# A change to a kernel

A Trainium2 kernel in raw Bass. Each change is traced through the code before it is run; then its result is given, and at the end why.

## The inputs

From the reference program:

~~~python
kernel_name = 'mk_recurrent_d1_jaxref_r4_57a778'
~~~

The reference program's inputs, by name, type and shape:

~~~text
L0_attn_x: float32 [16, 512, 256]
L0_attn_ln0_w: float32 [256]
L0_attn_ln0_b: float32 [256]
L0_attn_ln1_w: float32 [256]
L0_attn_ln1_b: float32 [256]
L0_attn_ln2_w: float32 [256]
L0_attn_ln2_b: float32 [256]
L0_attn_time_decay: float32 [256]
L0_attn_time_first: float32 [256]
L0_attn_tmk: float32 [256]
L0_attn_tmv: float32 [256]
L0_attn_tmr: float32 [256]
L0_attn_Wk: float32 [256, 256]
L0_attn_Wv: float32 [256, 256]
L0_attn_Wr: float32 [256, 256]
L0_attn_Wo: float32 [256, 256]
L0_attn_cmk: float32 [256]
L0_attn_cmr: float32 [256]
L0_attn_Wfk: float32 [1024, 256]
L0_attn_Wfr: float32 [256, 256]
L0_attn_Wfv: float32 [256, 1024]
L0_ffn_Wg: float32 [256, 8]
L0_ffn_W1: float32 [8, 256, 512]
L0_ffn_W2: float32 [8, 512, 256]
~~~

## The kernel

This version passes the check below. Parts that the changes do not touch are left out, as marked.

~~~python
from contextlib import ExitStack
import concourse.bass as bass
from concourse import mybir
F32 = mybir.dt.float32
I32 = mybir.dt.int32
F32R = mybir.dt.float32r
ALU = mybir.AluOpType
ACT = mybir.ActivationFunctionType
AX_X = mybir.AxisListType.X
ds = bass.ds
P = 128
ROUTER_ROUNDS = 3
BIT_ROUND = 4
SELECT_ROUND = BIT_ROUND + 7
# ... lines 15 to 21 stand in the diff
        self.eng, self.sem, self.per_run, self.run, self.waited = eng, sem, per_run, run, waited
        self.k = 0
    def then(self, ins):
        ins.then_inc(self.sem, 1)
        self.k += 1
        return self.k
    def wait(self, k=None):
        self.eng.wait_ge(self.sem, self.run * self.per_run + (self.k if k is None else k))
        if not isinstance(self.run, int):
            self.eng.sem_inc(self.waited)
    def end(self):
        assert self.k == self.per_run, (self.k, self.per_run)
def rwkv_times_moe(nc, x, xT, vec, ln0_w, ln0_b, WkT, WvT, WrT, WoT, WfkT, WfrT, WfvT, Wg, W1, W2,
                   consts, tile_iota, token_ids, pad_rows, sorted_list, xs_rows, out):
    T, C = x.shape
    SEQ = 512
    NB = T // SEQ
    CH = C // P
    J = SEQ // P
# ... lines 41 to 43 left out
    E, _, F = W1.shape
# ... lines 45 to 47 left out
    NT = sorted_list.shape[0] // P
    NCH = NTILE // J
    LT = NTILE // (NB - LIST_ROUND)
    assert CH == 2 and J == 4 and E * NCH == P and NT >= NTILE + E - 1 and NT % RING == 0
    assert NB == 4 * (ROUTER_ROUNDS + 1) and BIT_ROUND == ROUTER_ROUNDS + 1 and NTILE % LT == 0
    with ExitStack() as ctx:
# ... lines 54 to 57 left out
        s_ring = sb("s_ring", [P, 4 * J * C])
# ... lines 59 to 63 left out
        w0_bc = sb("w0_bc", [P, C])
        b0_bc = sb("b0_bc", [P, C])
# ... lines 66 to 77 left out
        mv1 = sb("mv1", [P, J, 2])
# ... lines 79 to 84 left out
        mix_hi, mix_lo = (sb(n, [P, CH, SEQ], F32R) for n in ("mix_hi", "mix_lo"))
# ... lines 86 to 89 left out
        def part(n):
            at[0] += n
            assert at[0] <= ARENA
            return arena[:, at[0] - n:at[0]]
        first_dead = at[0]
        mixA = part(3 * CH * SEQ).rearrange("p (m c t) -> p m c t", m=3, c=CH)
        kvs = part(3 * CH * SEQ).rearrange("p (m c t) -> p m c t", m=3, c=CH)
        E1 = part(CH * SEQ).rearrange("p (c t) -> p c t", c=CH)
        E2 = part(CH * SEQ).rearrange("p (c t) -> p c t", c=CH)
# ... lines 99 to 112 stand in the diff
        wk, wv, wr, wo, wfr = (part(CH * C).rearrange("p (k n) -> p k n", k=CH) for _ in range(5))
        wfk = kf2.rearrange("p h t -> p (h t)")[:, 0:CH * HID].rearrange("p (k n) -> p k n", k=CH)
        wfv = part(HC * C).rearrange("p (k n) -> p k n", k=HC)
        DESK = 10240
        desk = sb("desk", [P, DESK])
        xa = [desk[:, i * 1024:(i + 1) * 1024].rearrange("p (j c) -> p j c", j=J) for i in range(2)]
        xta = [desk[:, 2048 + i * 1024:3072 + i * 1024].rearrange("p (k t) -> p k t", k=CH) for i in range(2)]
        ra = 4096
        NE = NTILE * E
# ... lines 122 to 126 left out
        logits, probs, work, pexp, selT, oneT, win, mask8 = (routing() for _ in range(8))
# ... lines 128 to 145 left out
        rows = ring(2 * C, RING)
        xn_t = ring(C, 2)
        xnT = [a.rearrange("p (k t) -> p k t", k=CH) for a in ring(C, 2)]
        w1_t = [a.rearrange("p (k f) -> p k f", k=CH) for a in ring(CH * F, 2)]
        hT_t = [a.rearrange("p (f t) -> p f t", f=FK) for a in ring(F, 2)]
        th_t = ring(C, 2)
        out_t = ring(C, RING)
        list_sb = sb("list_sb", [P, NT, 4], I32)
        row_idx = [sb(f"row_idx{i}", [P, 1], I32) for i in range(RING)]
        s_idx = sb("s_idx", [P, RING], I32)
        out_idx = [sb(f"out_idx{i}", [P, 1], I32) for i in range(RING)]
        info_t = [sb(f"info_t{i}", [P, 4]) for i in range(RING)]
        psT = ctx.enter_context(nc.psum_tensor("psT", [P, 2, 512], F32))
        psM = ctx.enter_context(nc.psum_tensor("psM", [P, 3, 512], F32))
        psKV = ctx.enter_context(nc.psum_tensor("psKV", [P, 2, 512], F32))
        psR = ctx.enter_context(nc.psum_tensor("psR", [P, 512], F32))
        names = """waited params_in ident_in consts_in xa_in0 xa_in1 xta_in0 xta_in1 weights_in proj_w_in wg_in halved
# ... lines 163 to 169 stand in the diff
        kf_done relu_done sq_done fr_done sigf_done kv_done s_done s_mult rstd1_step rstd2_step
        rows_zeroed idx_ready s_idx_ready info_ready xn_done turned mlp_in_ready h_done gelu_done y_done tanh_done
        combine_step combined""".split()
        names += [f"{n}{i}" for n in ("gathered", "s_gathered") for i in range(RING)] + [f"rows_out{i}" for i in range(RING)]
        S = {n: sem(n) for n in names}
        def tile_row(b):
            return s_ring[:, ds((b & 3) * (J * C), J * C)]
        def wait_run(eng, s, value):
# ... lines 178 to 183 stand in the diff
        y_ps = [psM[:, 2, 0:C], psR[:, 0:C]]
        def steps(eng, step, first=-3):
            for t in range(first, RING):
                step(t, t % RING, t // RING)
            with eng.Fori(1, NT // RING - 1) as g:
                for i in range(RING):
                    step(RING * g + i, i, g)
            for t in range(NT - RING, NT):
# ... lines 192 to 194 left out
        def _(sp):
            def load_tokens(n):
                if n >= 2:
                    sp.wait_ge(S["a_stats"], n - 1)
                sp.dma_start(xa[n % 2], xrows[:, n * J:(n + 1) * J, :]).then_inc(S[f"xa_in{n % 2}"], 16)
            def load_channels(n):
                if n >= 2:
                    sp.wait_ge(S["logits_done"], n - 1)
                sp.dma_start(xta[n % 2], xT_k[:, :, n * SEQ:(n + 1) * SEQ]).then_inc(S[f"xta_in{n % 2}"], 16)
            def load_weights(ready, *pairs):
                for w_sb, w_dram in pairs:
                    sp.dma_start(w_sb, w_dram.rearrange("(k p) n -> p k n", p=P)).then_inc(S[ready], 16)
            def load_x(b):
                sp.dma_start(x_in, xrows[:, ds(b * J, J), :]).then_inc(S["x_in"], 16)
            def copy_x(b):
                sp.dma_start(xs_store[:, ds(b * J, J), 0:C], xrows[:, ds(b * J, J), :]).then_inc(S["x_out"], 16)
            def x_free(b):
                wait_run(sp, S["embedded"], b)
            def store_s(b):
                wait_run(sp, S["s_done"], b + 1)
                sp.dma_start(xs_store[:, ds(b * J, J), C:2 * C],
                             tile_row(b).rearrange("p (j c) -> p j c", j=J)).then_inc(S["s_out"], 16)
            load_tokens(0)
            sp.dma_start(x_in, xrows[:, 0:J, :]).then_inc(S["x_in"], 16)
            load_tokens(1)
            sp.dma_start(cst[:], consts[:, 0:5 * P].rearrange("p (i q) -> p i q", i=5)).then_inc(S["ident_in"], 16)
            sp.dma_start(wg_sb.rearrange("p (k e) -> p k e", k=CH),
                         Wg.rearrange("(k p) e -> p k e", p=P)).then_inc(S["wg_in"], 16)
            sp.dma_start(vecs[:], vec.rearrange("(c p) n -> p c n", p=P)).then_inc(S["params_in"], 16)
            sp.dma_start(w0_bc[:], ln0_w.partition_broadcast(P)).then_inc(S["params_in"], 16)
            sp.dma_start(b0_bc[:], ln0_b.partition_broadcast(P)).then_inc(S["params_in"], 16)
# ... lines 226 to 231 left out
            load_weights("weights_in", (wo, WoT), (wfv, WfvT), (wfk, WfkT), (wfr, WfrT))
            sp.dma_start(erev, consts[:, 5 * P:5 * P + E]).then_inc(S["consts_in"], 16)
            sp.dma_start(iota_sb[0:1, :], tile_iota).then_inc(S["consts_in"], 16)
            sp.dma_start(ids_sb, token_ids).then_inc(S["consts_in"], 16)
            sp.dma_start(sorted_list, pad_rows).then_inc(S["pads_out"], 16)
            x_free(1)
            load_x(1)
            for n in (4, 5):
# ... lines 240 to 260 stand in the diff
                             W2[e].rearrange("(k p) f -> p k f", p=P)).then_inc(S["w2_in"], 16)
            store_s(NB - 3)
            for b in range(NB - 5, NB):
                copy_x(b)
            sp.wait_ge(S["list_scattered"], 16 * NTILE)
            sp.dma_start(list_sb[:].rearrange("p n w -> p (n w)"),
                         sorted_list.rearrange("(p n) w -> p (n w)", p=P)).then_inc(S["list_in"], 16)
            sp.wait_ge(S["att_done"], CH * NB)
            for e in range(E):
                sp.dma_start(w1_sb.rearrange("p (e k f) -> p e k f", e=E, k=CH)[:, e],
                             W1[e].rearrange("(k p) f -> p k f", p=P)).then_inc(S["w1_in"], 16)
            store_s(NB - 2)
            store_s(NB - 1)
        @block.gpsimd
        def _(pool):
            pool.memset(minus_half[:], -0.5).then_inc(S["pool_const"], 1)
            pool.wait_ge(S["pool_const"], 1)
            mv = mvA.rearrange("p (n s) -> p n s", s=2)
            sv = small.rearrange("p (k n) -> p k n", n=NTILE)
            def norm_scales(g, first, last):
                st = Steps(pool, S["pow_ready"], 8, g, S["waited"])
                n = slice(first * J, (last + 1) * J)
                mean, var, half = mv[:, n, 0], mv[:, n, 1], minus_half[:, n]
# ... lines 284 to 303 left out
            def add_to_list(b, half):
                wait_run(pool, S["list_cur"], b - (LIST_ROUND - 1))
                if isinstance(b, int) and b == LIST_ROUND:
# ... lines 307 to 309 left out
                                            info_cur[:, j, :], None).then_inc(S["list_scattered"], 16)
            def rstd(b, stats, mv, lnw, cf, step, ready):
                st = Steps(pool, S[step], 2, b, S["waited"])
                wait_run(pool, S[stats], b + 1)
                pool.tensor_scalar(lnw[:, 0], mv[:, :, 1], EPS, 1.0, ALU.add, ALU.mult)
                st.then(pool.tensor_scalar(lnw[:, 1], mv[:, :, 0], -1.0, 0.0, ALU.mult, ALU.add))
                st.wait()
                st.then(pool.tensor_tensor(cf[:, 0], lnw[:, 0], minus_half[:, 0:J], ALU.pow))
# ... lines 318 to 323 stand in the diff
                rstd(b, "ln2_stats", mv2, lnw2, cf2, "rstd2_step", "cf2_ready")
            def zero_rows():
                pool.wait_ge(S["att_done"], CH * NB)
# ... lines 327 to 342 stand in the diff
            for b in range(ROUTER_ROUNDS):
                round_(b)
                norm_scales(b + 2, 4 * b + 4, 4 * b + 7)
# ... lines 346 to 354 stand in the diff
                                        bass.IndirectOffsetOnAxis(row_idx[i][:, 0:1], axis=0),
                                        bounds_check=T - 1, oob_is_err=False).then_inc(S[f"gathered{i}"], 16)
            def gather_s(t):
                pool.wait_ge(S["s_idx_ready"], 1)
                pool.indirect_dma_start(rows[t][:, C:2 * C], None, xs_rows.rearrange("t (h c) -> (t h) c", h=2),
                                        bass.IndirectOffsetOnAxis(s_idx[:, t:t + 1], axis=0),
                                        bounds_check=2 * T - 1, oob_is_err=False).then_inc(S[f"s_gathered{t}"], 16)
            def scatter(t, i):
# ... lines 363 to 367 left out
            for t in range(RING):
                gather(t, t, slice(0, C), x[:, :])
            pool.wait_ge(S["x_out"], 16 * NB)
            pool.wait_ge(S["s_out"], 16 * NB)
            for t in range(RING):
                gather_s(t)
            with pool.Fori(0, NT // RING - 1) as g:
# ... lines 375 to 382 left out
        def _(act):
            act.wait_ge(S["params_in"], 48)
            act.activation(wneg[:], vecs[:, :, V["decay"]], ACT.Exp).then_inc(S["decay_exp"], 1)
            def norm0(b):
                wait_run(act, S["fetched"], b + 1)
                wait_run(act, S["x_in"], 16 * b + 16)
                for j in range(J):
                    ins = act.activation(x_in[:, j], x_in[:, j], ACT.Identity,
                                         scale=stats_cur[:, j, 0:1], bias=stats_cur[:, j, 1:2])
                ins.then_inc(S["x0_ready"], 1)
            def norm(b, cf, cf_ready, ready):
                wait_run(act, S[cf_ready], b + 1)
                xs = tile_row(b)
                for j in range(J):
                    ins = act.activation(hn[:, j], xs[:, j * C:(j + 1) * C], ACT.Identity,
                                         scale=cf[:, 0, j:j + 1], bias=cf[:, 1, j:j + 1])
                ins.then_inc(S[ready], 1)
            def affine(b, tr_done, w, bias, ready):
                wait_run(act, S[tr_done], b + 1)
                for c in range(CH):
                    act.activation(hT[:, c, 1:SEQ + 1], psT[:, c, :], ACT.Identity,
                                   scale=vecs[:, c, V[w]:V[w] + 1], bias=vecs[:, c, V[bias]:V[bias] + 1]
                                   ).then_inc(S[ready], 1)
            def norm1(b):
                if not (isinstance(b, int) and b < 2):
                    wait_run(act, S["tr2_done"], b - 1)
                norm(b, cf1, "cf1_ready", "hn1_ready")
            def affine1(b):
                if not (isinstance(b, int) and b < 2):
                    wait_run(act, S["mixr2_done"], b - 1)
                affine(b, "tr1_done", "ln1_w", "ln1_b", "h1_ready")
            def norm2(b):
                if not (isinstance(b, int) and b == NB - 1):
                    wait_run(act, S["tr1_done"], b + 2)
                norm(b, cf2, "cf2_ready", "hn2_ready")
            def affine2(b):
                if not (isinstance(b, int) and b == NB - 1):
                    wait_run(act, S["mix1_done"], 2 * b + 4)
                    wait_run(act, S["mixr1_done"], b + 2)
# ... lines 422 to 432 left out
            def exponents(b, c):
                wait_run(act, S["pre_done"], b * CH + (c + 1))
                act.activation(E2[:, c], qb[c], ACT.Relu, bias=wneg[:, c:c + 1]).then_inc(S["relu2_done"], 1)
            def exps(b):
                act.activation(E1, E1, ACT.Exp).then_inc(S["exp_done"], 1)
                wait_run(act, S["relu2_done"], b * CH + CH)
                act.activation(E2, E2, ACT.Exp, scale=-1.0).then_inc(S["exp_done"], 1)
            def logs(b):
                for c in range(CH):
                    wait_run(act, S["state_done"], b * CH + (c + 1))
                    act.activation(lb[c][:, 1:SEQ + 1], lb[c][:, 1:SEQ + 1], ACT.Ln).then_inc(S["log_done"], 1)
            def shares(b):
                for c in range(CH):
                    wait_run(act, S["gap_done"], b * CH + (c + 1))
                    act.activation(E1[:, c], qb[c], ACT.Tanh, scale=-0.5, bias=half_w[:, c:c + 1]
                                   ).then_inc(S["past_done"], 1)
                for c in range(CH):
                    act.activation(E2[:, c], qb[c], ACT.Tanh, scale=-0.5, bias=half_u[:, c:c + 1]
# ... lines 451 to 465 left out
                for u in range(2):
                    act.wait_ge(S["fr_done"], 2 * b + (u + 1))
                    act.activation(sigf[:, u * 512:(u + 1) * 512], psM[:, (HC + u) % 3, :],
                                   ACT.Tanh, scale=0.5).then_inc(S["sigf_done"], 1)
            def relus(b, *chunks):
                for h in chunks:
                    relu(b, h)
            def squares(b, *chunks):
# ... lines 474 to 482 stand in the diff
                        relus(b - 1, h)
                        squares(b - 1, h - 1)
                shares(b)
                if ffn:
                    relus(b - 1, 6, 7)
                    squares(b - 1, 5, 6, 7)
                if softmax:
                    act.wait_ge(S["route_exp_in"], 1)
                    act.activation(probs, logits, ACT.Exp).then_inc(S["route_exp_out"], 1)
                if ahead:
                    norm1(b + 1)
                if ffn:
# ... lines 495 to 502 stand in the diff
                    take_kvr(b + 1, 2, 4)
                affine2(b)
                for c in range(CH):
                    if ahead:
                        take_kvr(b + 1, 4 + c, 5 + c)
                        exponents(b + 1, c)
# ... lines 509 to 514 stand in the diff
            act.wait_ge(S["weights_in"], 16 * 4)
            act.activation(wfk_hi[:], wfk, ACT.Copy).then_inc(S["wfk_hi_done"], 1)
            take_kvr(0, 0, 2)
            norm0(1)
            take_kvr(0, 2, 4)
            exponents(0, 0)
            exponents(0, 1)
            exps(0)
            take_kvr(0, 4, 6)
            round_(0, ffn=False)
            with act.Fori(1, ROUTER_ROUNDS) as b:
                round_(b)
            round_(ROUTER_ROUNDS, softmax=True)
# ... lines 528 to 534 stand in the diff
                relus(NB - 1, h)
            sigmoid_fr(NB - 1)
            squares(NB - 1, HC - 2, HC - 1)
            def xn(t, i, g):
                act.wait_ge(S[f"gathered{i}"], g * 16 + 16)
                wait_run(act, S["info_ready"], t + 1)
                if not (isinstance(t, int) and t < 2):
                    wait_run(act, S["turned"], t - 1)
                nf = info_t[i]
                act.activation(xn_t[i % 2], rows[i][:, 0:C], ACT.Identity, scale=nf[:, 2:3], bias=nf[:, 3:4]
# ... lines 545 to 564 left out
            steps(act, step)
        @block.tensor
        def _(pe):
# ... lines 568 to 609 left out
            def turn(b, ready, done):
                wait_run(pe, S[ready], b + 1)
# ... lines 612 to 615 left out
            def turn1(b):
                if not (isinstance(b, int) and b < 2):
                    wait_run(pe, S["h2_ready"], CH * b - CH)
                turn(b, "hn1_ready", "tr1_done")
# ... lines 620 to 622 left out
            def project(b, *ms):
                for m in ms:
# ... lines 625 to 627 left out
                    else:
                        wait_run(pe, S["mixr1_done"], b + 1)
# ... lines 630 to 644 left out
            def project_out(b):
# ... lines 646 to 649 left out
                for j in range(J):
                    for c in range(CH):
                        ins = pe.matmul(psM[:, 1 + j // 2, (j % 2) * C:(j % 2 + 1) * C],
                                        att[:, c, j * P:(j + 1) * P], wo[:, c, :], start=(c == 0), stop=(c == CH - 1))
# ... lines 654 to 678 left out
            def receptance(b):
                wait_run(pe, S["mixr2_done"], b + 1)
                for u in range(2):
                    pe.wait_ge(S["relu_done"], b * HC + (HC + u - 2))
                    for j in (2 * u, 2 * u + 1):
                        for k in range(CH):
                            ins = pe.matmul(psM[:, (HC + u) % 3, (j % 2) * C:(j % 2 + 1) * C],
# ... lines 686 to 688 left out
            def channel_out(b, j):
# ... lines 690 to 693 left out
                for h in range(HC):
                    ins = pe.matmul(psKV[:, j // 2, (j % 2) * C:(j % 2 + 1) * C], kf2[:, h, j * P:(j + 1) * P],
                                    wfv[:, h, :], start=(h == 0), stop=(h == HC - 1))
                ins.then_inc(S["kv_done"], 1)
            def round_(b, extra, ffn=True, ahead=True):
                if ffn:
                    hidden(b - 1, extra, b)
                    receptance(b - 1)
                    channel_out(b - 1, 0)
                else:
                    extra(b, 0)
                if ahead:
                    turn1(b + 1)
                if ffn and ahead:
                    channel_out(b - 1, 1)
                project_out(b)
                if not ahead:
                    channel_out(b - 1, 1)
                extra(b, 1)
                if ahead:
                    project(b + 1, 0, 1)
                extra(b, 2)
                if ffn:
                    channel_out(b - 1, 2)
                turn2(b)
                if ahead:
                    project(b + 1, 2)
                if ffn:
                    channel_out(b - 1, 3)
                extra(b, 3)
# ... lines 724 to 733 left out
            round_(0, router_point, ffn=False)
            with pe.Fori(1, ROUTER_ROUNDS) as b:
                round_(b, router_point)
            round_(ROUTER_ROUNDS, softmax)
            with pe.Fori(BIT_ROUND, SELECT_ROUND) as b:
                round_(b, sum_bit)
            round_(SELECT_ROUND, route)
            with pe.Fori(LIST_ROUND, NB - 1) as b:
                round_(b, nothing)
            round_(NB - 1, nothing, ahead=False)
# ... lines 744 to 763 left out
            def mlp_out(t, i):
                src = expert_at[0:1, t:t + 1] if isinstance(t, int) else expert_at[0:1, ds(t, 1)]
                w = pe.value_load(src, min_val=0, max_val=(E - 1) * FK * C)
# ... lines 767 to 769 left out
                for f in range(FK):
                    ins = pe.matmul(y_ps[i % 2], hT_t[i % 2][:, f, :], w2_sb[:, ds(w + f * C, C)],
# ... lines 772 to 782 left out
            channel_out(NB - 1, 3)
            pe.wait_ge(S["w2_in"], 16 * E)
            pe.wait_ge(S["relu_done"], HC * NB)
            pe.wait_ge(S["sigf_done"], 2 * NB)
            mlp_in(0, 0)
            steps(pe, step, 0)
        @block.vector
        def _(v):
# ... lines 791 to 798 stand in the diff
                v.wait_ge(S["decay_exp"], 1)
                v.tensor_scalar(half_w[:], wneg[:], 0.5, None, ALU.mult)
                v.tensor_scalar(wneg[:], wneg[:], -1.0, None, ALU.mult)
# ... lines 802 to 808 stand in the diff
                v.tensor_tensor(wfk_lo[:], wfk, wfk_hi[:].bitcast(F32), ALU.subtract).then_inc(S["halved"], 1)
                v.wait_ge(S["halved"], 1)
            def router_weights():
                v.wait_ge(S["wg_mean"], 1)
                for k in range(CH):
                    ins = v.scalar_tensor_tensor(wgc[:, k * E:(k + 1) * E], psR[:, 0:E], -1.0 / C,
                                                 wg_sb[:, k * E:(k + 1) * E], ALU.mult, ALU.add)
                ins.then_inc(S["wg_ready"], 1)
# ... lines 817 to 840 left out
            over_e = lambda a: a.rearrange("p (t o) -> p t o", o=1).to_broadcast([P, NTILE, E])
            sm = lambda k: small[:, k * NTILE:(k + 1) * NTILE]
            def scores():
# ... lines 844 to 851 left out
                v.wait_ge(S["pow_ready"], 8 * (ROUTER_ROUNDS + 2))
                R.then(v.tensor_tensor(te(logits), te(logits), info[:, :, 2:3].to_broadcast([P, NTILE, E]), ALU.mult))
# ... lines 854 to 856 left out
                v.tensor_tensor(te(logits), te(logits), over_e(sm(6)), ALU.subtract).then_inc(S["route_exp_in"], 1)
# ... lines 858 to 872 left out
            t_f, bit, cand, kept, cnt = (tiny[:, k:k + 1] for k in range(5))
            def try_bit(b, point):
# ... lines 875 to 880 left out
                else:
                    wait_run(v, S["bit_summed"], (b - BIT_ROUND) * 4 + bits)
                    v.tensor_scalar(bit.bitcast(I32), bit.bitcast(I32), 1, None, ALU.logical_shift_right)
                    st.then(v.scalar_tensor_tensor(kept, psR[:, 0:1], float(CAP), cand, ALU.is_ge, ALU.mult))
                    st.wait()
                    st.then(v.tensor_tensor(t_f, t_f, kept, ALU.max))
# ... lines 887 to 901 left out
            def count_ties():
                v.wait_ge(S["bit_summed"], 30)
                v.wait_ge(S["bit_counted"], 30)
                R.then(v.scalar_tensor_tensor(kept, psR[:, 0:1], float(CAP), cand, ALU.is_ge, ALU.mult))
                R.wait()
                R.then(v.tensor_tensor(t_f, t_f, kept, ALU.max))
# ... lines 908 to 912 left out
                R.then(v.tensor_tensor_scan(win, ones[:, 0:1].to_broadcast([P, SEQ]), work, 0.0, ALU.mult, ALU.add))
            def select():
# ... lines 915 to 917 left out
                R.then(v.tensor_tensor(tiny[:, 8:9], tiny[:, 7:8], psR[:, 1:2], ALU.subtract))
# ... lines 919 to 923 left out
            def choose():
# ... lines 925 to 943 left out
                R.then(v.tensor_tensor(te(work), te(work),
                                       erev.rearrange("p (o e) -> p o e", o=1).to_broadcast([P, NTILE, E]), ALU.mult))
# ... lines 946 to 954 left out
            def place_tokens():
# ... lines 956 to 969 left out
                R.then(v.tensor_tensor(c8(4), c8(3), c8(2), ALU.subtract))
                R.wait()
                R.then(v.tensor_scalar(c8(5), c8(4), float(P), -1.0, ALU.mult, ALU.add))
                R.then(v.tensor_tensor(work, work, logits, ALU.subtract))
                R.wait()
                R.then(v.tensor_tensor(et(work), et(work), c8(5).rearrange("p (e o) -> p e o", o=1).to_broadcast([P, E, NTILE]),
# ... lines 976 to 994 left out
                R.then(v.tensor_tensor(tw3, iota_sb[0:1, :].rearrange("p (n o) -> p n o", o=1).to_broadcast([1, NT, E]),
                                       c8(3)[0:1, :].rearrange("p (o e) -> p o e", o=1).to_broadcast([1, NT, E]), ALU.is_ge))
# ... lines 997 to 1003 left out
            def list_part(b):
                n = b - LIST_ROUND
                if not (isinstance(b, int) and b == LIST_ROUND):
# ... lines 1007 to 1009 left out
                              info[:].rearrange("p t w -> p (t w)")[:, ds(n * (4 * LT), 4 * LT)].bitcast(I32)
                              ).then_inc(S["list_cur"], 1)
            def listing(b, point):
                if point == 0:
                    list_part(b)
            def fetch(b):
                if not (isinstance(b, int) and b == 0):
                    wait_run(v, S["x0_ready"], b)
# ... lines 1018 to 1027 stand in the diff
                    ins = v.bn_aggr(mv[:, j], bnst[:, j])
                ins.then_inc(S[ready], 1)
# ... lines 1030 to 1036 stand in the diff
                for c in range(CH):
                    v.wait_ge(S[ready], CH * b + (c + 1))
                    st.then(v.tensor_tensor(dmix[:, c], hT[:, c, 1:SEQ + 1], hT[:, c, 0:SEQ], ALU.subtract))
                for i, (dst, m, done) in enumerate(outs):
                    for c in range(CH):
                        if i == 0:
                            st.wait(c + 1)
                        ins = v.scalar_tensor_tensor(dst[:, c], dmix[:, c], vecs[:, c, V[m]:V[m] + 1],
                                                     hT[:, c, 0:SEQ], ALU.mult, ALU.add)
# ... lines 1046 to 1050 left out
            def mix1(b):
                if not (isinstance(b, int) and b < 2):
                    wait_run(v, S["mix2_done"], b - 1)
                mix(b, "h1_ready", "mix1_step", [(mixA[:, 0], "tmk", "mix1_done"), (mixA[:, 1], "tmv", "mix1_done"),
                                                 (mixA[:, 2], "tmr", "mixr1_done")])
            def mix2(b):
                mix(b, "h2_ready", "mix2_step", [(kx, "cmk", "mixk_done"), (mixB_r, "cmr", "mixr2_done")])
                for c in range(CH):
                    v.wait_ge(S["mixk_hi"], CH * b + (c + 1))
                    ins = v.tensor_tensor(mix_lo[:, c], kx[:, c], mix_hi[:, c].bitcast(F32), ALU.subtract)
                ins.then_inc(S["mix2_done"], 1)
            def wkv_start(b):
                st = Steps(v, S["wkv_step"], WKV_STEPS, b, S["waited"])
                for c in range(CH):
                    v.wait_ge(S["kvr_ready"], b * (3 * CH) + (c + 1))
                    st.then(v.tensor_tensor_scan(pp[c][:, 1:SEQ + 1], wneg[:, c:c + 1].to_broadcast([P, SEQ]),
                                                 kvs[:, 0, c, :], -1e38, ALU.add, ALU.max))
                for c in range(CH):
                    st.wait(1 + c)
                    st.then(v.tensor_tensor(qb[c], pp[c][:, 0:SEQ], kvs[:, 0, c, :], ALU.subtract))
                for c in range(CH):
                    st.wait(3 + c)
                    v.tensor_scalar(E1[:, c], qb[c], wneg[:, c:c + 1], 0.0, ALU.add, ALU.min).then_inc(S["pre_done"], 1)
            def wkv_state(b):
                v.wait_ge(S["exp_done"], 2 * b + 2)
                for c in range(CH):
                    v.tensor_tensor_scan(lb[c][:, 1:SEQ + 1], E1[:, c], E2[:, c], 0.0, ALU.mult, ALU.add
                                         ).then_inc(S["state_done"], 1)
            def wkv_gap(b):
                for c in range(CH):
                    wait_run(v, S["log_done"], b * CH + (c + 1))
                    v.tensor_tensor(qb[c], qb[c], lb[c][:, 0:SEQ], ALU.add).then_inc(S["gap_done"], 1)
            def wkv_mix(b):
                st = Steps(v, S["wkv_step"], WKV_STEPS, b, S["waited"])
# ... lines 1085 to 1117 stand in the diff
                for c in range(CH):
                    st.wait(sums[c])
                    v.scalar_tensor_tensor(att[:, c], r[:, c], 1.0, E2[:, c], ALU.add, ALU.mult
                                           ).then_inc(S["att_done"], 1)
# ... lines 1122 to 1136 stand in the diff
                else:
                    extra(b, 1)
                wkv_mix(b)
                if not (isinstance(b, int) and b < 2):
                    extra(b, 1)
            def residual1(b):
                st = Steps(v, S["ln2_step"], 1, b, S["waited"])
                v.wait_ge(S["o_done"], b + 1)
                xs = tile_row(b)
                v.tensor_tensor(xs, xs, psM[:, 1:3, :].rearrange("p b n -> p (b n)"), ALU.add).then_inc(S["x2_done"], 1)
                wait_run(v, S["x2_done"], b + 1)
                moments(b, mv2, st, "ln2_stats")
                st.end()
            def gate_out(b):
                v.wait_ge(S["kv_done"], J * b + J)
                v.wait_ge(S["sigf_done"], 2 * b + 2)
                v.scalar_tensor_tensor(sigf, sigf, 1.0, psKV[:].rearrange("p b n -> p (b n)"), ALU.add, ALU.mult
                                       ).then_inc(S["s_mult"], 1)
            def residual2(b):
# ... lines 1156 to 1162 stand in the diff
                    v.wait_ge(S["params_in"], 48)
                v.tensor_tensor(x_in, x_in, over_j(w0_bc), ALU.mult).then_inc(S["scaled0"], 1)
            def embed_shift(b):
                wait_run(v, S["scaled0"], b + 1)
                v.tensor_tensor(tile_row(b).rearrange("p (j c) -> p j c", j=J), x_in, over_j(b0_bc), ALU.add
                                ).then_inc(S["embedded"], 1)
            def index_of(t):
                return list_sb[:, t, 0:1] if isinstance(t, int) else list_sb[:, ds(t, 1), 0:1].rearrange("p n w -> p (n w)")
            def take_index(t, i):
# ... lines 1172 to 1183 left out
            def round_(b, extra, ffn=True, ahead=True, further=True):
                wkv(b, extra, ahead, further)
                if ahead:
                    mix1(b + 1)
                residual1(b)
                extra(b, 2)
                if ahead:
                    wkv_start(b + 1)
                else:
# ... lines 1193 to 1198 stand in the diff
            fetch(0)
            statistics(1, 1, 0)
            embed_scale(0)
            embed_shift(0)
            moments1(0)
            statistics(2, 0, 1)
            statistics(3, 1, 1)
            decay_parts()
            mix1(0)
            v.wait_ge(S["pow_ready"], 16)
            fetch(1)
            wkv_start(0)
# ... lines 1211 to 1218 stand in the diff
                round_(b, try_bit)
            round_(SELECT_ROUND, route)
            round_(LIST_ROUND, route)
            with v.Fori(LIST_ROUND + 1, NB - 2) as b:
                round_(b, listing)
            round_(NB - 2, listing, further=False)
            round_(NB - 1, listing, ahead=False, further=False)
            gate_out(NB - 2)
            residual2(NB - 2)
            def mlp_input(t, i):
# ... lines 1229 to 1234 left out
                v.tensor_copy(xnT[i % 2].rearrange("p k t -> p (k t)"), psT[:, i % 2, 0:C]
                              ).then_inc(S["mlp_in_ready"], 1)
            def combine(t, i, g):
# ... lines 1238 to 1243 left out
                st.then(v.scalar_tensor_tensor(out_t[i], y_ps[i % 2], info_t[i][:, 1:2],
                                               rows[i][:, C:2 * C], ALU.mult, ALU.mult))
# ... lines 1246 to 1248 left out
                v.tensor_tensor(out_t[i], th, rows[i][:, 0:C], ALU.add).then_inc(S["combined"], 1)
# ... lines 1250 to 1267 left out
            steps(v, step, 0)
def kernel(**inputs):
# ... lines 1270 to 1274 left out
    T, C = x.shape
    E = a["L0_ffn_Wg"].shape[1]
    names = dict(ln1_w="ln1_w", ln1_b="ln1_b", ln2_w="ln2_w", ln2_b="ln2_b", decay="time_decay",
                 first="time_first", tmk="tmk", tmv="tmv", tmr="tmr", cmk="cmk", cmr="cmr")
# ... lines 1279 to 1283 left out
    NT = T // P + E
# ... lines 1285 to 1301 left out
    args = [nc.dram_tensor(n, v.shape, mybir.dt.from_np(v.dtype), kind="ExternalInput").ap() for n, v in feeds.items()]
    args.append(nc.dram_tensor("sorted_list", (NT * P, 4), I32, kind="Internal").ap())
    args.append(nc.dram_tensor("xs_rows", (T, 2 * C), F32, kind="Internal").ap())
    args.append(nc.dram_tensor("out_0_dram", (T, C), F32, kind="ExternalOutput").ap())
# ... lines 1306 to 1308 left out
~~~

## The check

Each version is built for the chip and then run in the instruction-level simulator with its race detector on. The run must end, and the outputs must be finite and agree with the reference within bounds. A version can fail by a data race, a semaphore race, a deadlock, NaN or inf, wrong values, a read of memory that it has not written, or a refusal by the build. The simulator fills memory that was never written with NaN and refuses most reads of bytes that still belong to an earlier tile.

## Change 1, to the kernel above

~~~diff
--- before.py
+++ after.py
@@ -15,7 +15,7 @@
 LIST_ROUND = SELECT_ROUND + 1
 RING = 6
 R_PEXP, R_COUNTS, R_SEL, R_ONEHOT, R_KEPT, R_ALL = 9, 13, 18, 30, 31, 54
-WKV_STEPS = 16
+WKV_STEPS = 14
 PARAMS = ["ln1_w", "ln1_b", "ln2_w", "ln2_b", "decay", "first", "tmk", "tmv", "tmr", "cmk", "cmr"]
 class Steps:
     def __init__(self, eng, sem, per_run, run, waited):
@@ -99,14 +99,13 @@
         qb = [part(SEQ) for _ in range(CH)]
         pp = [part(SEQ + 1) for _ in range(CH)]
         lb = [part(SEQ + 1) for _ in range(CH)]
-        yy = [part(SEQ + 1) for _ in range(CH)]
+        x_in = part(J * C).rearrange("p (j c) -> p j c", j=J)
         att = part(CH * SEQ).rearrange("p (c t) -> p c t", c=CH)
         dmix = part(CH * SEQ).rearrange("p (c t) -> p c t", c=CH)
         kx = part(CH * SEQ).rearrange("p (c t) -> p c t", c=CH)
         hT = part(CH * (SEQ + 1)).rearrange("p (c t) -> p c t", c=CH)
         hn = part(J * C).rearrange("p (j c) -> p j c", j=J)
         moe_end = at[0]
-        x_in = part(J * C).rearrange("p (j c) -> p j c", j=J)
         mixB_r = part(CH * SEQ).rearrange("p (c t) -> p c t", c=CH)
         kf2 = part(HC * SEQ).rearrange("p (h t) -> p h t", h=HC)
         sigf = part(J * C)
@@ -163,7 +162,7 @@
         a_step a_stats logits_done logits_kept wg_mean wg_ready decay_exp pool_const columns_set
         var_ready pow_ready bit_step bit_counted bit_summed route_step route_pe route_exp_in route_exp_out
         probs_turned routed pads_out list_cur list_scattered list_in w1_in w2_in
-        x_in x_out s_out fetched x0_ready scaled0 embedded moments_step ln1_stats cf1_ready hn1_ready tr1_done
+        x_in x_out s_out fetched x0_ready scaled0 embedded moments_step moments_begun ln1_stats cf1_ready hn1_ready tr1_done
         h1_ready mix1_step mix1_done mixr1_done proj_done kvr_ready wkv_step pre_done relu2_done exp_done att_done o_done
         state_done log_done gap_done past_done now_done
         x2_done ln2_step ln2_stats cf2_ready hn2_ready tr2_done h2_ready mix2_step mixk_done mixk_hi wfk_hi_done mix2_done mixr2_done
@@ -178,6 +177,7 @@
             eng.wait_ge(s, value)
             if not isinstance(value, int):
                 eng.sem_inc(S["waited"])
+        over_j = lambda a: a[:].rearrange("p (o c) -> p o c", o=1).to_broadcast([P, J, C])
         xT_k = xT.rearrange("(k p) t -> p k t", p=P)
         xrows = x.rearrange("(n p) c -> p n c", p=P)
         xs_store = xs_rows.rearrange("(n p) c -> p n c", p=P)
@@ -240,21 +240,18 @@
                 load_tokens(n)
                 load_channels(n)
             for b in range(ROUTER_ROUNDS):
-                if b + 2 == 4:
-                    store_s(0)
-                    sp.wait_ge(S["s_out"], 16)
                 x_free(b + 2)
                 load_x(b + 2)
                 for n in range(4 * b + 6, min(4 * b + 10, NB)):
                     load_tokens(n)
                     load_channels(n)
-            store_s(1)
+            store_s(0)
             with sp.Fori(5, NB) as b:
                 x_free(b)
-                wait_run(sp, S["s_out"], (b - 3) * 16)
                 load_x(b)
-                store_s(b - 3)
+                store_s(b - 4)
                 copy_x(b - 5)
+            store_s(NB - 4)
             sp.wait_ge(S["routed"], 1)
             for e in range(E):
                 sp.dma_start(w2_sb.rearrange("p (e k f) -> p e k f", e=E, k=FK)[:, e],
@@ -318,6 +315,18 @@
                 st.wait()
                 pool.tensor_tensor(cf[:, 1], lnw[:, 1], cf[:, 0], ALU.mult).then_inc(S[ready], 1)
                 st.end()
+            def embed_scale(b):
+                wait_run(pool, S["x0_ready"], b + 1)
+                if not (isinstance(b, int) and b == 2):
+                    wait_run(pool, S["moments_begun"], b)
+                pool.tensor_tensor(x_in, x_in, over_j(w0_bc), ALU.mult).then_inc(S["scaled0"], 1)
+            def embed_shift(b):
+                wait_run(pool, S["scaled0"], b + 1)
+                wait_run(pool, S["mixr1_done"], b)
+                if not (isinstance(b, int) and b < 4):
+                    wait_run(pool, S["s_out"], (b - 3) * 16)
+                pool.tensor_tensor(tile_row(b).rearrange("p (j c) -> p j c", j=J), x_in, over_j(b0_bc), ALU.add
+                                   ).then_inc(S["embedded"], 1)
             def rstd1(b):
                 rstd(b, "ln1_stats", mv1, lnw1, cf1, "rstd1_step", "cf1_ready")
             def rstd2(b):
@@ -327,16 +336,24 @@
                 for i in range(RING):
                     ins = pool.memset(rows[i], 0.0)
                 ins.then_inc(S["rows_zeroed"], 1)
-            def round_(b, listing=False, ahead=True):
+            def round_(b, listing=False, ahead=True, further=True):
+                first = isinstance(b, int) and b == 0
                 if listing:
                     add_to_list(b, 0)
+                if further and not first:
+                    embed_scale(b + 2)
                 if ahead:
                     rstd1(b + 1)
                 if listing:
                     add_to_list(b, 1)
                 if not ahead:
                     zero_rows()
+                if further and not first:
+                    embed_shift(b + 2)
                 rstd2(b)
+                if first:
+                    embed_scale(b + 2)
+                    embed_shift(b + 2)
             norm_scales(0, 0, 0)
             rstd1(0)
             norm_scales(1, 1, 3)
@@ -346,9 +363,10 @@
             with pool.Fori(ROUTER_ROUNDS, LIST_ROUND) as b:
                 round_(b)
             round_(LIST_ROUND, listing=True)
-            with pool.Fori(LIST_ROUND + 1, NB - 1) as b:
+            with pool.Fori(LIST_ROUND + 1, NB - 2) as b:
                 round_(b, listing=True)
-            round_(NB - 1, listing=True, ahead=False)
+            round_(NB - 2, listing=True, further=False)
+            round_(NB - 1, listing=True, ahead=False, further=False)
             def gather(t, i, columns=slice(0, 2 * C), source=xs_rows[:, :]):
                 wait_run(pool, S["idx_ready"], t + 1)
                 pool.indirect_dma_start(rows[i][:, columns], None, source,
@@ -474,9 +492,12 @@
                 for h in chunks:
                     square(b, h)
             def round_(b, ffn=True, ahead=True, softmax=False, further=True):
+                first = isinstance(b, int) and b == 0
                 if ffn:
                     relus(b - 1, 0, 1)
                     squares(b - 1, 0)
+                if further and not first:
+                    norm0(b + 2)
                 logs(b)
                 if ffn:
                     for h in range(2, 6):
@@ -495,8 +516,6 @@
                     sigmoid_fr(b - 1)
                 if ahead:
                     affine1(b + 1)
-                    if further:
-                        norm0(b + 2)
                     take_kvr(b + 1, 0, 2)
                 norm2(b)
                 if ahead:
@@ -509,6 +528,8 @@
                     split_mix(b, c)
                 if ahead:
                     exps(b + 1)
+                if first:
+                    norm0(2)
             norm0(0)
             norm1(0)
             affine1(0)
@@ -528,7 +549,7 @@
             with act.Fori(BIT_ROUND, NB - 2) as b:
                 round_(b)
             round_(NB - 2, further=False)
-            round_(NB - 1, ahead=False)
+            round_(NB - 1, ahead=False, further=False)
             relus(NB - 1, 0, 1)
             for h in range(2, HC):
                 squares(NB - 1, h - 2)
@@ -791,8 +812,7 @@
             v.memset(hT[:, :, 0:1], 0.0)
             for c in range(CH):
                 v.memset(pp[c][:, 0:1], -1e38)
-                v.memset(lb[c][:, 0:1], 0.0)
-                ins = v.memset(yy[c][:, 0:1], 0.0)
+                ins = v.memset(lb[c][:, 0:1], 0.0)
             ins.then_inc(S["columns_set"], 1)
             v.wait_ge(S["columns_set"], 1)
             def decay_parts():
@@ -802,7 +822,7 @@
                 v.tensor_scalar(half_u[:], vecs[:, :, V["first"]], 0.5, None, ALU.mult)
             def prepare():
                 v.wait_ge(S["weights_in"], 16 * 4)
-                v.tensor_scalar(wo.rearrange("p k n -> p (k n)"), wo.rearrange("p k n -> p (k n)"), 0.125, None, ALU.mult)
+                v.tensor_scalar(wo.rearrange("p k n -> p (k n)"), wo.rearrange("p k n -> p (k n)"), 0.25, None, ALU.mult)
                 v.tensor_scalar(wfv.rearrange("p k n -> p (k n)"), wfv.rearrange("p k n -> p (k n)"), 0.5, None,
                                 ALU.mult)
                 v.wait_ge(S["wfk_hi_done"], 1)
@@ -1018,10 +1038,12 @@
                 v.tensor_copy(stats_cur[:].rearrange("p j s -> p (j s)"),
                               stats0[:].rearrange("p t s -> p (t s)")[:, ds(b * (2 * J), 2 * J)]
                               ).then_inc(S["fetched"], 1)
-            def moments(b, mv, st, ready):
+            def moments(b, mv, st, ready, begun=None):
                 xs = tile_row(b)
                 for j in range(J):
                     ins = v.bn_stats(bnst[:, j], xs[:, j * C:(j + 1) * C])
+                    if j == 0 and begun:
+                        ins.then_inc(S[begun], 1)
                 st.then(ins)
                 st.wait()
                 for j in range(J):
@@ -1030,7 +1052,7 @@
             def moments1(b):
                 st = Steps(v, S["moments_step"], 1, b, S["waited"])
                 wait_run(v, S["embedded"], b + 1)
-                moments(b, mv1, st, "ln1_stats")
+                moments(b, mv1, st, "ln1_stats", "moments_begun")
                 st.end()
             def mix(b, ready, step, outs):
                 st = Steps(v, S[step], CH, b, S["waited"])
@@ -1085,33 +1107,29 @@
                 st.k = 2 * CH
                 val, r = kvs[:, 1], kvs[:, 2]
                 v.wait_ge(S["kvr_ready"], b * (3 * CH) + 3 * CH)
-                kept, fresh = [], []
+                kept, steps = [], []
                 for c in range(CH):
                     wait_run(v, S["past_done"], b * CH + (c + 1))
                     kept.append(st.then(v.tensor_scalar(pp[c][:, 1:SEQ + 1], E1[:, c], -0.5, 0.5, ALU.mult, ALU.add)))
                 for c in range(CH):
                     st.wait(kept[c])
-                    fresh.append(st.then(v.scalar_tensor_tensor(E1[:, c], E1[:, c], 1.0, val[:, c], ALU.add, ALU.mult)))
-                means = []
-                for c in range(CH):
-                    st.wait(fresh[c])
-                    means.append(st.then(v.tensor_tensor_scan(yy[c][:, 1:SEQ + 1], pp[c][:, 1:SEQ + 1], E1[:, c],
-                                                              0.0, ALU.mult, ALU.add)))
-                news = []
-                for c in range(CH):
-                    st.wait(means[c])
-                    news.append(st.then(v.scalar_tensor_tensor(val[:, c], val[:, c], 2.0, yy[c][:, 0:SEQ],
-                                                               ALU.mult, ALU.subtract)))
+                    steps.append(st.then(v.tensor_tensor(E1[:, c, 1:SEQ], val[:, c, 1:SEQ], val[:, c, 0:SEQ - 1],
+                                                         ALU.subtract)))
+                dist = []
+                for c in range(CH):
+                    st.wait(steps[c])
+                    dist.append(st.then(v.tensor_tensor_scan(lb[c][:, 1:SEQ + 1], pp[c][:, 0:SEQ], E1[:, c],
+                                                             0.0, ALU.mult, ALU.add)))
                 wait_run(v, S["now_done"], b * CH + CH)
-                steps_to = []
-                for c in range(CH):
-                    st.wait(news[c])
-                    steps_to.append(st.then(v.scalar_tensor_tensor(E2[:, c], E2[:, c], 1.0, val[:, c],
-                                                                   ALU.add, ALU.mult)))
+                back = []
+                for c in range(CH):
+                    st.wait(dist[c])
+                    back.append(st.then(v.scalar_tensor_tensor(E2[:, c], E2[:, c], -1.0, lb[c][:, 1:SEQ + 1],
+                                                               ALU.add, ALU.mult)))
                 sums = []
                 for c in range(CH):
-                    st.wait(steps_to[c])
-                    sums.append(st.then(v.scalar_tensor_tensor(E2[:, c], yy[c][:, 0:SEQ], 2.0, E2[:, c],
+                    st.wait(back[c])
+                    sums.append(st.then(v.scalar_tensor_tensor(E2[:, c], val[:, c], 2.0, E2[:, c],
                                                                ALU.mult, ALU.add)))
                 if not (isinstance(b, int) and b == 0):
                     wait_run(v, S["o_done"], b)
@@ -1122,15 +1140,21 @@
                 st.end()
             def wkv(b, extra, ahead, further):
                 wkv_state(b)
-                if ahead:
-                    embed_scale(b + 1)
+                first = isinstance(b, int) and b == 0
+                if first:
+                    embed_scale(1)
                 extra(b, 0)
                 wkv_gap(b)
+                if first:
+                    embed_shift(1)
                 if ahead:
-                    embed_shift(b + 1)
                     moments1(b + 1)
-                    if further:
-                        fetch(b + 2)
+                    if first:
+                        fetch(2)
+                    if isinstance(b, int) and b == 1:
+                        v.wait_ge(S["pow_ready"], 24)
+                    if further and not first and not (isinstance(b, int) and b == NB - 3):
+                        fetch(b + 3)
                 if not (isinstance(b, int) and b < 2):
                     gate_out(b - 2)
                     residual2(b - 2)
@@ -1156,7 +1180,6 @@
                 wait_run(v, S["s_mult"], b + 1)
                 xs = tile_row(b)
                 v.tensor_tensor(xs, xs, sigf, ALU.add).then_inc(S["s_done"], 1)
-            over_j = lambda a: a[:].rearrange("p (o c) -> p o c", o=1).to_broadcast([P, J, C])
             def embed_scale(b):
                 wait_run(v, S["x0_ready"], b + 1)
                 if isinstance(b, int) and b == 0:
@@ -1193,6 +1216,8 @@
                     first_indices()
                 extra(b, 3)
                 mix2(b)
+                if isinstance(b, int) and b == 0:
+                    fetch(3)
             statistics(0, 0, 0)
             router_weights()
             v.wait_ge(S["pow_ready"], 8)
@@ -1211,8 +1236,6 @@
             prepare()
             round_(0, router_point, ffn=False)
             for b in range(1, ROUTER_ROUNDS):
-                if b == 2:
-                    v.wait_ge(S["pow_ready"], 24)
                 round_(b, router_point)
             round_(ROUTER_ROUNDS, softmax)
             with v.Fori(BIT_ROUND, SELECT_ROUND) as b:
~~~

### Trace

1. The diff in order.
   - `WKV_STEPS` goes from 16 to 14.
   - `yy` (2×513 floats) leaves the arena. `x_in` (1024 floats) takes its place, so `moe_end` drops by 2 floats.
   - Semaphore `moments_begun` is new, and `over_j` moves up.
   - sp drops its `s_out` waits and stores `s` one round later.
   - pool gains `embed_scale` and `embed_shift` for tiles 2 and up.
   - act calls `norm0(b + 2)` before `logs(b)`, and at the end in round 0.
   - vector drops the `yy` memset, scales `wo` by 0.25, rewrites `wkv_mix`, and fetches `b + 3`.
   - The `pow_ready` 24 wait moves into round 1.

2. Sizes. T = 512·NB and NB = 4·(3+1) = 16, so NTILE = 64. E·NCH = 128 with NCH = 16 gives E = 8. BIT_ROUND is 4, SELECT_ROUND 11, LIST_ROUND 12.

3. Is the new wkv algebra right? Let kept_t be in `pp[1+t]` and D_t = v_t − y_{t−1}. Then D_t = (v_t − v_{t−1}) + kept_{t−1}·D_{t−1}, which is the scan over `pp[c][:, 0:SEQ]` with `E1`. Next, `(E2 - 1) * D` is −2·past·D, and adding 2·val gives 2·wkv. The factor r + 1 makes it 4, so 0.25 is right. The old chain gave 8, matching 0.125.

4. What is in column 0? `E1[:, c, 0]` keeps act's tanh, written before `past_done`. There `qb` is about −1e38, so the tanh is 1 and kept_0 is 0. `pp[c][:, 0]` is −1e38 times the initial 0.0, finite. D_0 = 1 is multiplied by E2 − 1 = 0 at t = 0 and by kept_0 = 0 at t = 1. No stray value survives, and no NaN.

5. Steps and orders in `wkv_mix`. The start counts 4, then kept, steps, dist, back and sums add 2 each: 14. Each consumer has `st.wait(...)` on its producer; `lb` was last read by `wkv_gap`, whose `gap_done` act waits for before raising the `past_done` that `wkv_mix` waits for, and `back` waits for `dist`. `val` is now read until `sums`. The waits of `take_kvr` that guard its overwrite are in left-out lines, so nothing is concluded from them.

6. Tile 2 on pool. `x0_ready` 3 comes from `norm0(2)` at the end of act round 0, which needs `fetch(2)` and `load_x(2)`. That load needs `embedded` 2, raised by vector's `embed_shift(1)`. `w0_bc` and `b0_bc` arrived before act passed `params_in` 48, so `x0_ready` carries that order. Both pool operands and the output are in SBUF, which the Trainium skill's GPSIMD page allows (only PSUM is barred).

7. A middle trip, pool round 5. `embed_scale(7)` waits `x0_ready` 8 and `moments_begun` 7, from `moments1(6)` in vector round 5. `embed_shift(7)` waits `mixr1_done` 7, from `mix1(6)`, and `s_out` 64. Store 3 is issued by sp in iteration 7 after `embedded` 7, once `s_done` is 4, from `residual2(3)` in vector round 5. `rstd1(6)` precedes `embed_shift(7)`, so `mix1(6)` is not blocked behind it.

8. Can `s_out` be filled by another store? Store 4 is issued in iteration 8 after `x_free(8)`, so after `embed_shift(7)` passed its wait. The first behind the loop, `store_s(12)`, has no `x_free`, but `s_done` 13 comes from vector round 14, after `moments1(15)` waited for `embedded` 16. The count is unambiguous. The DMA page of the Trainium skill warns of exactly this sharing, and this chain closes it.

9. Early deadlock. `embed_shift(4)` needs `store_s(0)`, queued behind `load_tokens(15)`, which waits `a_stats` 14, hence statistics in vector round 2 point 1. That point follows `wkv_mix(2)` and does not depend on `embed_shift(4)`. `fetch(4)` in round 1 waits `pow_ready` 24, raised by pool after its round 0; its statistics 4 to 7 fall in vector round 0. No cycle appears.

10. Fetch indices. Round 0 does `fetch(2)` and `fetch(3)`, round 1 `fetch(4)`, round b `fetch(b+3)`. Round 12 gives `fetch(15)`, the last valid tile. Is round 13 stopped? The guard is `not (isinstance(b, int) and b == NB - 3)`, and NB − 3 = 13. Round 13 is called from `with v.Fori(LIST_ROUND + 1, NB - 2) as b: round_(b, listing)`, that is Fori(13, 14). `further` keeps its default True.

11. Is `b` an int there? The code treats loop variables as non-ints: `if not isinstance(value, int): eng.sem_inc(...)`. With such a `b` the guard is true and `fetch(16)` is emitted. Its wait, `x0_ready` 16, is met by `norm0(15)` in act round 13, so it does run. It reads `ds(b * (2 * J), 2 * J)` at 16·8 = 128, columns 128 to 135. `stats0` flattened is "t s", which should be 64·2 = 128 columns (its allocation is left out). The read lies past the end. Before the change this round fetched 15, at 120 to 127. Only a one-trip Fori that yields an int would save it, and the printed lines do not show that.

12. Other end trips. Pool embeds 2 to 15 over rounds 0 to 13, and act's `norm0` likewise. `x_in` in the MoE region is last used before `att_done` 32, ahead of `zero_rows` and the w1 loads. The placement of the rings is left out.

13. Weighing. The recurrence, the stores and the pool handoff close. The fault that remains is `fetch(16)` in vector round 13, a read beyond `stats0` on every schedule if the loop variable is symbolic. The forecast is an out-of-bounds access, with doubt about how a single-trip loop is built.

Verdict before the run: it reads memory that it has not written, or goes out of bounds (chance of passing: 42 in 100).

### Result

The version passed the check. It also gave the right result on a Trainium2 chip.

## Why change 1 passed

A near version deadlocked:

~~~text
DeadlockException: Deadlock detected!
simulate(): machine quiescent with 52 timeline(s) still parked — deadlock:
  core 0 I-1703: parked on SemWait { wait: SyncWait { sync_type: semaphore, id: 141, ant_name: Some("fetched"), wait_mode: sem_ge_imm, wait_value: Some(18), wait_reg: None }, receive_overhead_ns: 4 }
  core 0 I-203: parked on SemWait { wait: SyncWait { sync_type: semaphore, id: 187, ant_name: Some("s_done"), wait_mode: sem_ge_imm, wait_value: Some(14), wait_reg: None }, receive_overhead_ns: 0 }
[cut]
~~~

From that version to this one:

~~~diff
--- before.py
+++ after.py
@@ -550,5 +550,5 @@
                 round_(b)
             round_(NB - 2, further=False)
-            round_(NB - 1, ahead=False)
+            round_(NB - 1, ahead=False, further=False)
             relus(NB - 1, 0, 1)
             for h in range(2, HC):
~~~

The place that could break most easily is the move of `norm0(b + 2)` in the Activation `round_`. It used to sit under `if ahead:` and `if further:`. Now only `if further and not first:` guards it, before `logs(b)`, so `ahead=False` no longer suppresses it.

The last round is NB − 1 = 15, and `further` defaults to True. `round_(NB - 1, ahead=False)` would therefore call `norm0(17)`, whose `wait_run(act, S["fetched"], b + 1)` asks for 18. The Vector engine is meant to fetch tiles 0 to 15, which raises `fetched` to 16. Even one surplus fetch would make only 17.

The near version shows this: its message has a wait on `fetched` for 18. The wait on `s_done` for 14 is the follow-on, likely `store_s(13)`. `residual2(13)` follows `wkv_gap(15)`, which needs `logs(15)`, and those stand behind the parked `norm0(17)`.

`round_(NB - 1, ahead=False, further=False)` removes the call. The last Activation call is then `norm0(15)` in round 13, waiting for 16. The deciding rule comes from the code and the message: a semaphore wait must not exceed the increments its producer issues.

The trace in hindsight. Step 11 went wrong. It took `b` in `with v.Fori(LIST_ROUND + 1, NB - 2) as b:` as symbolic and concluded that `fetch(16)` is emitted. The bounds are 13 and 14, one trip. The guard `isinstance(b, int) and b == NB - 3` can fire only in round 13, and that round is reached only through this loop. The guard has a purpose only if a one-trip loop yields an int. That was printed evidence against the forecast. The pass fits it, but no printed line proves it. Step 13 then called the read certain only "if the loop variable is symbolic", yet ranked it first. The pass reports no such fault in this version.

Step 12 dismissed the decisive place with "act's `norm0` likewise" for rounds 0 to 13. It never ran Activation rounds 14 and 15, where the changed guard depends on `further=False`. The recounts in steps 7, 8 and 10 (apart from round 13) and the algebra of steps 3 and 4 hold.

To carry over. When a call moves out from under one of two guards, run the final rounds of every engine with their actual flags and compare the largest wait value with the producer's total. Before blaming a one-trip loop for a surplus call, ask what its int-only guard could otherwise be for.
